# A change to a kernel

A Trainium2 kernel in raw Bass. Each change is traced through the code before it is run; then its result is given, and at the end why.

## The inputs

From the reference program:

~~~python
kernel_name = 'mk_gnn_ffn_d2_gnn_r8_62f190'
~~~

The reference program's inputs, by name, type and shape:

~~~text
x: float32 [6250, 256]
src: int32 [100000]
dst: int32 [100000]
edge_attr_256: float32 [100000, 256]
L0_gnn_W_f: float32 [256, 128]
L0_gnn_a_src_f: float32 [4, 32]
L0_gnn_a_dst_f: float32 [4, 32]
L0_gnn_b_f: float32 [128]
L0_gnn_W_b: float32 [256, 128]
L0_gnn_a_src_b: float32 [4, 32]
L0_gnn_a_dst_b: float32 [4, 32]
L0_gnn_b_b: float32 [128]
L0_gnn_W_fuse: float32 [256, 256]
L0_gnn_b_fuse: float32 [256]
L0_gnn_gamma: float32 [256]
L0_gnn_beta: float32 [256]
L0_gnn_run_mean: float32 [256]
L0_gnn_run_var: float32 [256]
L0_ffn_Wg: float32 [256, 8]
L0_ffn_bg: float32 [8]
L0_ffn_W1: float32 [8, 256, 512]
L0_ffn_b1: float32 [8, 512]
L0_ffn_W2: float32 [8, 512, 256]
L0_ffn_b2: float32 [8, 256]
L1_gnn_Wq: float32 [256, 256]
L1_gnn_bq: float32 [256]
L1_gnn_Wk: float32 [256, 256]
L1_gnn_bk: float32 [256]
L1_gnn_Wv: float32 [256, 256]
L1_gnn_bv: float32 [256]
L1_gnn_We: float32 [256, 256]
L1_gnn_Ws: float32 [256, 256]
L1_gnn_bs: float32 [256]
L1_ffn_W_fx: float32 [256, 512]
L1_ffn_b_fx: float32 [512]
L1_ffn_W_x: float32 [256, 512]
L1_ffn_b_x: float32 [512]
L1_ffn_W_slice: float32 [64, 64]
L1_ffn_b_slice: float32 [64]
L1_ffn_W_q: float32 [64, 64]
L1_ffn_W_k: float32 [64, 64]
L1_ffn_W_v: float32 [64, 64]
L1_ffn_W_out: float32 [512, 256]
L1_ffn_b_out: float32 [256]
L1_ffn_temperature: float32 [1, 8, 1, 1]
~~~

## The kernel

This version passes the check below. Parts that the changes do not touch are left out, as marked.

~~~python
import concourse.bass as bass
from concourse import mybir
from contextlib import ExitStack
FP32 = mybir.dt.float32
BF16 = mybir.dt.bfloat16
I32 = mybir.dt.int32
ALU = mybir.AluOpType
ACT = mybir.ActivationFunctionType
AX = mybir.AxisListType
P = 128
N, D = 6250, 256
E = 100000
NI = -(-N // P)
NG, GT = 7, 7
assert NG * GT == NI
B = 8
T = 784
EP = P * T
NBLK = T // B
LO = 64
KEYS = P * LO
H, C = 8, 32
DEN, MX = H * C, H * C + H
SW = H * C + 2 * H
TW = 136
BIG = 1.0e30
LN_EPS = BN_EPS = 1e-5
EXP = 8
HID = 512
class Chip:
    def semaphores(self, phase, prefix):
        made = []
        def semaphore(name):
            made.append(self.nc.alloc_semaphore(prefix + name))
            return made[-1]
        def clear():
            self.nc.clear_and_free_semaphores(made)
# ... lines 38 to 43 stand in the diff
    return v[lo:lo + n].rearrange("(a n) -> a n", a=1).to_broadcast([P, n])
def layernorm_stats(c, v, w, x_of, n, sqrt_in, sqrt_out, turn):
    for j in range(n):
        c.nc.vector.bn_stats(w["stats"][:, j, :], x_of(j))
    v.drain()
    for j in range(n):
# ... lines 50 to 55 left out
def constants(c):
    nc = c.nc
    with ExitStack() as s:
        made = s.enter_context(nc.semaphore("const_made"))
        got = s.enter_context(nc.semaphore("x_loaded"))
        zero = s.enter_context(nc.semaphore("pad_zeroed"))
        block = s.enter_context(nc.Block())
        @block.gpsimd
        def _(pool):
# ... lines 65 to 68 left out
            nc.gpsimd.affine_select(out=c.ident[:], in_=c.ident[:], compare_op=ALU.not_equal, fill=1.0,
                                    base=0, pattern=[[-1, P]], channel_multiplier=1)
            nc.gpsimd.affine_select(out=c.tri[:], in_=c.tri[:], compare_op=ALU.is_gt, fill=0.0,
                                    base=0, pattern=[[-1, P]], channel_multiplier=1)
            nc.gpsimd.affine_select(out=c.triT[:], in_=c.triT[:], compare_op=ALU.is_gt, fill=0.0,
                                    base=0, pattern=[[1, P]], channel_multiplier=-1)
            nc.gpsimd.iota(c.cols[:], [[1, P]], base=0, channel_multiplier=0,
                           allow_small_or_imprecise_dtypes=True)
            pool.drain()
            nc.gpsimd.memset(c.one[:], 1.0)
            nc.gpsimd.memset(c.zrow[:], 0.0).then_inc(made, 1)
        @block.vector
        def _(v):
            nc.vector.memset(c.x[96:128, :], 0.0).then_inc(zero, 1)
            v.wait_ge(made, 1)
            nc.vector.tensor_copy(c.identb[:], c.ident[:])
            nc.vector.tensor_copy(c.colsb[:], c.cols[:])
            v.drain()
        @block.sync
        def _(sp):
# ... lines 89 to 98 stand in the diff
        sb = lambda n, shape, dt=FP32: s.enter_context(nc.sbuf_tensor(n, shape, dt))
        sem = lambda n: s.enter_context(nc.semaphore(n))
        pb = lambda n: s.enter_context(nc.psum_tensor(n, [P, 512], FP32))
        W = sb("t_W", [P, 2, 2 * TW])
        av = sb("t_av", [P, 4, 4])
        WT = sb("t_WT", [P, 2, 2, P])
# ... lines 105 to 107 left out
        row = sb("t_row", [P, 2, GT, TW])
        psT = [pb("t_psT0"), pb("t_psT1")]
        psO = [pb("t_psO0"), pb("t_psO1")]
        loaded, zeroed, wt, wtc, wa, ready = (sem("t_" + n) for n in ("ld", "z", "wt", "wtc", "wa", "rdy"))
        vin, root, xr, tr, tc, mm, oc, st = (sem("t_" + n) for n in ("vin", "root", "xr", "tr", "tc", "mm", "oc", "st"))
        block = s.enter_context(nc.Block())
        names = [("L0_gnn_a_src_f", 0), ("L0_gnn_a_dst_f", 1), ("L0_gnn_a_src_b", 2), ("L0_gnn_a_dst_b", 3)]
        @block.sync
        def _(sp):
            for d, name in enumerate(("L0_gnn_W_f", "L0_gnn_W_b")):
                sp.dma_start(W[:, :, d * TW:d * TW + P], A[name].rearrange("(k p) c -> p k c", p=P)).then_inc(loaded, 16)
            sp.wait_ge(zeroed, 1)
            for name, at in names:
                for h in range(4):
                    sp.dma_start(av[h * 32:(h + 1) * 32, at, h:h + 1],
                                 A[name][h:h + 1, :].rearrange("a c -> c a")).then_inc(loaded, 16)
            with sp.Fori(0, NG) as g:
                sp.wait_ge(oc, (g + 1) * GT)
                sp.wait_ge(loaded, 16 * 18)
                for d, tab in enumerate((c.t1, c.t2)):
                    sp.dma_start(tab.rearrange("(p i) w -> p (i w)", i=NI)[:, bass.ds(g * (GT * TW), GT * TW)],
                                 row[:, d, :, :]).then_inc(st, 16)
            sp.wait_ge(st, 32 * NG)
        @block.vector
        def _(v):
            nc.vector.memset(av[:], 0.0).then_inc(zeroed, 1)
            with v.Fori(0, NG) as g:
                layernorm_stats(c, v, w, lambda j: c.x[:, bass.ds((g * GT + j) * D, D)], GT, vin, root, g + 1)
                for j in range(GT):
                    nc.vector.tensor_scalar(xln[:, j, :], c.x[:, bass.ds((g * GT + j) * D, D)], w["mv"][:, j, 0:1],
                                            w["rstd"][:, j:j + 1], ALU.subtract, ALU.mult).then_inc(xr, 1)
                v.wait_ge(tr, (g + 1) * GT)
        @block.scalar
        def _(act):
# ... lines 142 to 152 left out
            with act.Fori(0, NG) as g:
                act.wait_ge(vin, g + 1)
                nc.scalar.activation(w["rstd"][:], w["rstd"][:], ACT.Sqrt).then_inc(root, 1)
                for j in range(GT):
                    act.wait_ge(tr, g * GT + j + 1)
                    nc.scalar.activation(xT[:, :, j * P:(j + 1) * P],
                                         psT[j % 2][:, 0:2 * P].rearrange("p (k n) -> p k n", k=2),
                                         ACT.Copy).then_inc(tc, 1)
                for j in range(GT):
                    act.wait_ge(mm, g * GT + j + 1)
                    nc.scalar.activation(row[:, :, j, :], psO[j % 2][:, 0:2 * TW].rearrange("p (d w) -> p d w", d=2),
                                         ACT.Copy).then_inc(oc, 1)
                act.wait_ge(st, (g + 1) * 32)
        @block.tensor
        def _(pe):
# ... lines 168 to 181 left out
            with pe.Fori(0, NG) as g:
                for j in range(GT):
# ... lines 184 to 186 left out
                    for k in range(2):
                        last = nc.tensor.transpose(psT[j % 2][:, k * P:(k + 1) * P], xln[:, j, k * P:(k + 1) * P], c.ident[:])
                    last.then_inc(tr, 1)
                for j in range(GT):
                    pe.wait_ge(tc, g * GT + j + 1)
                    if j >= 2:
                        pe.wait_ge(oc, g * GT + j - 1)
                    for k in range(2):
                        last = nc.tensor.matmul(psO[j % 2][:, 0:2 * TW], xT[:, k, j * P:(j + 1) * P], W[:, k, :],
# ... lines 196 to 407 stand in the diff
        sb = lambda n, shape, dt=FP32: s.enter_context(nc.sbuf_tensor(n, shape, dt))
        sem = c.semaphores(s, "a_")
        startn = sb("a_start", [P, 2, NI], I32)
        logit = sb("a_logit", [P, 2, NI, 4])
        idx = sb("a_idx", [P, 2, GT], I32)
        rows = sb("a_rows", [P, 2, GT, 4])
        val = sb("a_val", [P, 2, T, 4])
        first = sb("a_first", [P, 2, TW])
        ld, rl, sc, fg, vl, chunk = (sem(n) for n in ("ld", "rl", "sc", "fg", "vl", "chunk"))
        block = s.enter_context(nc.Block())
        @block.sync
        def _(sp):
            for d, (tab, rec) in enumerate(((c.t1, c.rec_d), (c.t2, c.rec_s))):
                sp.dma_start(c.rec[:, d, :, :], rec.rearrange("(p t) w -> p t w", p=P)).then_inc(rl, 16)
                sp.dma_start(startn[:, d, :], c.ends[d][0][0:NI * P].rearrange("(p i) -> p i", i=NI)).then_inc(ld, 16)
                sp.dma_start(logit[:, d, :, :], tab.rearrange("(p i) w -> p i w", i=NI)[:, :, 132:136]).then_inc(ld, 16)
            sp.wait_ge(sc, NG * 2 * GT * 16)
            for d, st in enumerate((c.st_f, c.st_b)):
                sp.dma_start(val[:, d, :, :], st[0:EP, :].rearrange("(p t) w -> p t w", p=P)).then_inc(vl, 16)
            sp.wait_ge(vl, 32)
        @block.gpsimd
        def _(pool):
# ... lines 430 to 441 left out
            for d, (tab, col) in enumerate(((c.t1, 0), (c.t2, 1))):
                pool.indirect_dma_start(first[:, d, :], None, tab,
                                        bass.IndirectOffsetOnAxis(ap=c.rec[:, d, 0, col:col + 1], axis=0)).then_inc(fg, 16)
# ... lines 445 to 463 left out
def edge_pass(c, layer):
    nc, A = c.nc, c.A
    U = 2
    B1 = B + 1
    state = c.state[layer]
    with ExitStack() as s:
        sb = lambda n, shape, dt=FP32: s.enter_context(nc.sbuf_tensor(f"e{layer}_{n}", shape, dt))
        sem = c.semaphores(s, f"e{layer}_")
        pb = lambda n: s.enter_context(nc.psum_tensor(f"e{layer}_{n}", [P, 512], FP32))
# ... lines 473 to 475 left out
        else:
            kv, q, ea = sb("kv", [P, U, B, 512]), sb("q", [P, U, B, D]), sb("ea", [P, U, B, D])
# ... lines 478 to 480 left out
            psT = [pb(f"psT{n}") for n in range(4)]
# ... lines 482 to 490 left out
        ld, gat0, gat1, eg0, eg1, used, exd, cwd, dnd, std, act_st, so0, so1, free, dump, tp, tcp, ep, ed = (
            sem(n) for n in ("ld", "gat0", "gat1", "eg0", "eg1", "used", "exd", "cwd", "dnd", "std", "acts", "so0",
                             "so1", "free", "dump", "tp", "tcp", "ep", "ed"))
        gat, eg, so = [gat0, gat1], [eg0, eg1], [so0, so1]
        block = s.enter_context(nc.Block())
        ngat = 2 * B * 16
        @block.sync
        def _(sp):
# ... lines 499 to 504 left out
            with sp.Fori(0, NBLK // U) as i:
                for u in range(U):
                    blk = i * U + u
# ... lines 508 to 515 left out
        def _(pool):
            pool.sem_inc(used, U)
            with pool.Fori(0, NBLK // U) as i:
                for u in range(U):
                    blk = i * U + u
# ... lines 521 to 538 left out
        def _(v):
# ... lines 540 to 549 left out
            with v.Fori(0, NBLK // U) as i:
                for u in range(U):
                    blk = i * U + u
# ... lines 553 to 665 left out
    hd = H // nd
    wd = hd * C
    with ExitStack() as s:
        sb = lambda n, shape, dt=FP32: s.enter_context(nc.sbuf_tensor(f"j{layer}_{n}", shape, dt))
        sem = c.semaphores(s, f"j{layer}_")
        pb = lambda n: s.enter_context(nc.psum_tensor(f"j{layer}_{n}", [P, 512], FP32))
        nxt = sb("nxt", [P, nd], I32)
        last, opened, key, first, before = (sb(n, [P, nd]) for n in ("last", "open", "key", "first", "before"))
        same, pen = sb("same", [P, nd, P]), sb("pen", [P, nd, P])
        junk = sb("junk", [P, nd, P])
# ... lines 676 to 678 left out
        psK = [pb("psK0"), pb("psK1")]
        psM = [pb("psM0"), pb("psM1")]
        psG = [pb("psG0"), pb("psG1")]
        nz, nl, kd, kr, mr, xd, fd, sd, gd = (sem(n) for n in ("nz", "nl", "kd", "kr", "mr", "xd", "fd", "sd", "gd"))
        block = s.enter_context(nc.Block())
        @block.sync
        def _(sp):
            sp.wait_ge(nz, 1)
            for d, rec in enumerate((c.rec_d, c.rec_s)[0:nd]):
                with nc.allow_non_contiguous_dma("one word of each partition's first record"):
                    sp.dma_start(nxt[0:P - 1, d:d + 1],
                                 rec.rearrange("(p t) w -> p t w", t=T)[1:P, 0, d:d + 1]).then_inc(nl, 16)
            sp.wait_ge(nl, 16 * nd)
# ... lines 692 to 744 left out
        def _(act):
            act.wait_ge(xd, 1)
            nc.scalar.activation(fac[:], fac[:], ACT.Exp).then_inc(fd, 1)
# ... lines 748 to 762 left out
    nc, A = c.nc, c.A
    nd = 2 if layer == 0 else 1
    hd = H // nd
# ... lines 766 to 769 left out
        sb = lambda n, shape, dt=FP32: s.enter_context(nc.sbuf_tensor(f"c{layer}_{n}", shape, dt))
        sem = c.semaphores(s, f"c{layer}_")
        pb = lambda n: s.enter_context(nc.psum_tensor(f"c{layer}_{n}", [P, 512], FP32))
# ... lines 773 to 776 left out
        oh = sb("oh", [P, nd, GT, P])
# ... lines 778 to 785 left out
        num, tmp = sb("num", [P, GT, D]), sb("tmp", [P, GT, D])
        psC = [pb("psC0"), pb("psC1")]
        ld, gat, tl, ohd, cm, ccd, xd, fd, used, tr, tc, mm, fs = (sem(n) for n in (
            "ld", "gat", "tl", "ohd", "cm", "ccd", "xd", "fd", "used", "tr", "tc", "mm", "fs"))
# ... lines 790 to 796 left out
        block = s.enter_context(nc.Block())
# ... lines 798 to 987 left out
def experts(c):
    nc, A = c.nc, c.A
    HC = HID // P
    halves = ((0, 4), (4, 3))
    with ExitStack() as s:
        sb = lambda n, shape, dt=FP32: s.enter_context(nc.sbuf_tensor("m_" + n, shape, dt))
        sem = c.semaphores(s, "m_")
        pb = lambda n: s.enter_context(nc.psum_tensor("m_" + n, [P, 512], FP32))
# ... lines 996 to 1001 left out
        gate, rank, mask = sb("gate", [P, GT, EXP]), sb("rank", [P, GT, EXP]), sb("mask", [P, GT, EXP])
# ... lines 1003 to 1006 left out
        psH = [pb(f"psH{n}") for n in range(HC)]
# ... lines 1008 to 1010 left out
        block = s.enter_context(nc.Block())
# ... lines 1012 to 1024 left out
        def _(pool):
            nc.gpsimd.memset(lower[:], 1.0)
            pool.drain()
            nc.gpsimd.affine_select(out=lower[:], in_=lower[:], compare_op=ALU.is_gt, fill=0.0, base=0,
                                    pattern=[[1, EXP], [-1, EXP]], channel_multiplier=0).then_inc(lw, 1)
# ... lines 1030 to 1131 left out
    nc, A = c.nc, c.A
    with ExitStack() as s:
        sb = lambda n, shape, dt=FP32: s.enter_context(nc.sbuf_tensor("q_" + n, shape, dt))
        sem = c.semaphores(s, "q_")
        pb = lambda n: s.enter_context(nc.psum_tensor("q_" + n, [P, 512], FP32))
# ... lines 1137 to 1140 left out
        psT = [pb("psT0"), pb("psT1")]
# ... lines 1142 to 1144 left out
        block = s.enter_context(nc.Block())
        @block.sync
        def _(sp):
            for n, (wn, bn) in enumerate((("Wq", "bq"), ("Wk", "bk"), ("Wv", "bv"), ("Ws", "bs"))):
                sp.dma_start(wall[:, :, n * D:(n + 1) * D], A["L1_gnn_" + wn].rearrange("(k p) n -> p k n", p=P)).then_inc(ld, 16)
                sp.dma_start(ball[:, n * D:(n + 1) * D], row_bcast(A["L1_gnn_" + bn], 0, D)).then_inc(ld, 16)
            with sp.Fori(0, NG) as g:
                sp.wait_ge(rows, g + 1)
                sp.dma_start(c.q.rearrange("(p i) w -> p (i w)", i=NI)[:, bass.ds(g * (GT * D), GT * D)], qrow[:]).then_inc(st, 16)
                sp.dma_start(c.kv.rearrange("(p i) w -> p (i w)", i=NI)[:, bass.ds(g * (2 * GT * D), 2 * GT * D)],
                             kvrow[:]).then_inc(st, 16)
            sp.wait_ge(st, 32 * NG)
# ... lines 1157 to 1176 left out
        def _(act):
            with act.Fori(0, NG) as g:
                root_and_copies(c, act, w, g, vin, root, tr, tc, psT, xT)
# ... lines 1180 to 1198 left out
        block = s.enter_context(nc.Block())
        @block.sync
        def _(sp):
            sp.dma_start(c.rec[:, 0, :, :], c.rec_d.rearrange("(p t) w -> p t w", p=P)).then_inc(rl, 16)
            sp.wait_ge(rl, 16)
        @block.vector
        def _(v):
            v.wait_ge(rl, 16)
            k = c.rec[:, 0, :, 0]
            nc.vector.memset(c.sep[:, 0, 0:1], 0.0)
            nc.vector.tensor_tensor(c.sep[:, 0, 1:T], k[:, 1:T], k[:, 0:T - 1], ALU.is_equal)
            v.drain()
            nc.vector.tensor_scalar(c.sep[:], c.sep[:], 1.0, BIG, ALU.subtract, ALU.mult)
            v.drain()
SH, SG, SC = 8, 64, 64
SQ = SH * SG // P
def slice_attention(c):
    nc, A = c.nc, c.A
    ones = D
    XW = D + 1
    with ExitStack() as s:
        sb = lambda n, shape, dt=FP32: s.enter_context(nc.sbuf_tensor("f_" + n, shape, dt))
        sem = c.semaphores(s, "f_")
# ... lines 1222 to 1266 left out
            def _(act):
                act.wait_ge(t1, 1)
                for q in range(4):
                    last = nc.scalar.activation(wxT[:, 2 * q:2 * q + 2, :, :].rearrange("p a b c -> p (a b c)"),
                                                psA[q][0:SC, :], ACT.Copy)
                last.then_inc(t1c, 1)
# ... lines 1273 to 1293 left out
        with ExitStack() as s2:
# ... lines 1295 to 1298 left out
            pb2 = lambda n: s2.enter_context(nc.psum_tensor("f2_" + n, [P, 512], FP32))
# ... lines 1300 to 1307 left out
            def _(sp):
                with sp.Fori(0, NG) as g:
                    sp.wait_ge(wrc, (g + 1) * GT)
                    sp.dma_start(c.wT[:, bass.ds(g * (SQ * GT * P), SQ * GT * P)], wtT[:]).then_inc(st, 16)
                sp.wait_ge(st, 16 * NG)
            @block.gpsimd
            def _(pool):
                nc.gpsimd.iota(real[:], [[1, NI]], base=0, channel_multiplier=NI,
                               allow_small_or_imprecise_dtypes=True).then_inc(ri, 1)
# ... lines 1317 to 1349 left out
            def _(act):
                with act.Fori(0, NG) as g:
                    root_and_copies(c, act, w, g, vin, root, tr, tc, psT, xT)
                    act.wait_ge(ex, g + 1)
                    nc.scalar.activation(flat(wt[:]), flat(wt[:]), ACT.Exp).then_inc(exd, 1)
                    for j in range(GT):
                        act.wait_ge(wr, g * GT + j + 1)
                        nc.scalar.activation(wtT[:, :, j * P:(j + 1) * P],
                                             psT[j % 2][:, :].rearrange("p (q n) -> p q n", q=SQ), ACT.Copy).then_inc(wrc, 1)
                    act.wait_ge(st, (g + 1) * 16)
# ... lines 1360 to 1389 left out
        with ExitStack() as s3:
# ... lines 1391 to 1407 left out
            def _(sp):
                for half in range(2):
                    sp.dma_start(sh[:].rearrange("g (q b) w -> g q b w", b=2)[:, :, half, :],
                                 sums[half * SG:(half + 1) * SG, :, :]).then_inc(mv, 16)
                sp.wait_ge(mv, 32)
                sp.wait_ge(back, 9)
                for half in range(2):
                    sp.dma_start(ow[half * SG:(half + 1) * SG, :, :],
                                 owh[:].rearrange("g (q b) w -> g q b w", b=2)[:, :, half, :]).then_inc(fin, 16)
                sp.wait_ge(fin, 32)
# ... lines 1418 to 1458 left out
            def _(act):
                act.wait_ge(back, 5)
                nc.scalar.activation(f3(at[:]), f3(at[:]), ACT.Exp).then_inc(mv, 1)
            @block.vector
            def _(v):
# ... lines 1464 to 1488 left out
                tt(at[:], h3(ps[7][0:SG, :]), hsc(mx[:]), ALU.subtract).then_inc(back, 1)
# ... lines 1490 to 1504 left out
        with ExitStack() as s4:
            wtT = s4.enter_context(nc.sbuf_tensor("f4_wtT", [P, 2, SQ, GT * P], FP32))
            psO = [s4.enter_context(nc.psum_tensor(f"f4_psO{n}", [P, 512], FP32)) for n in range(GT)]
            lw0, lw1, mmd, od, so = (sem("4" + n) for n in ("lw0", "lw1", "mm", "od", "so"))
            lw = [lw0, lw1]
            block = s4.enter_context(nc.Block())
            @block.sync
            def _(sp):
                for g in range(NG):
                    if g >= 2:
                        sp.wait_ge(mmd, g - 1)
# ... lines 1516 to 1524 stand in the diff
                    pe.wait_ge(lw[g % 2], 16 * (g // 2 + 1))
                    if g:
                        pe.wait_ge(od, g)
                    for j in range(GT):
                        for q in range(SQ):
                            last = nc.tensor.matmul(psO[j][:, 0:D], wtT[:, g % 2, q, j * P:(j + 1) * P], ow[:, q, :],
# ... lines 1531 to 1544 left out
def build(nc, A, out):
    c = Chip()
    c.nc, c.A, c.out = nc, A, out
    dram = lambda n, shape, dt=FP32: nc.dram_tensor(n, shape, dt).ap()
    c.t1, c.t2 = dram("t1", (NI * P, TW)), dram("t2", (NI * P, TW))
    c.rec_d, c.rec_s = dram("rec_d", (EP, 4), I32), dram("rec_s", (EP, 4), I32)
# ... lines 1551 to 1556 stand in the diff
        sb = lambda n, shape, dt=FP32: s.enter_context(nc.sbuf_tensor(n, shape, dt))
        c.x = sb("x", [P, NI * D])
        c.ident, c.tri, c.triT, c.cols = (sb(n, [P, P]) for n in ("ident", "tri", "triT", "cols"))
        c.identb, c.colsb = sb("identb", [P, P], BF16), sb("colsb", [P, P], BF16)
# ... lines 1561 to 1566 stand in the diff
        sort_edges(c)
        edges = s.enter_context(ExitStack())
        se = lambda n, shape, dt=FP32: edges.enter_context(nc.sbuf_tensor(n, shape, dt))
        c.rec, c.sep, c.ar = se("rec", [P, 2, T, 4], I32), se("sep", [P, 2, T]), se("ar", [P, T, 8])
        targets_logits(c)
# ... lines 1572 to 1579 left out
        c.rec, c.sep = se("rec1", [P, 1, T, 4], I32), se("sep1", [P, 1, T])
# ... lines 1581 to 1611 left out
~~~

## The check

Each version is built for the chip and then run in the instruction-level simulator with its race detector on. The run must end, and the outputs must be finite and agree with the reference within bounds. A version can fail by a data race, a semaphore race, a deadlock, NaN or inf, wrong values, a read of memory that it has not written, or a refusal by the build. The simulator fills memory that was never written with NaN and refuses most reads of bytes that still belong to an earlier tile. The race detector takes semaphore waits and drains, with what follows from them, as order. Queue order serves between TensorE's matmuls and transposes, except in the row-tile case below; on another engine it does not order a compute instruction's write after an earlier compute instruction's read, whatever the distance. It also counts as data races, when nothing orders them, two engines on one PSUM bank and 32-partition quadrant, reads included; two matmuls from different row tiles of one tiling mode into one bank and quadrant; and two Pool instructions in which different Q7 cores both read or both write the same 16 partitions, the cores being counted from each operand's start partition. A wait on an engine's compute instruction covers its earlier compute instructions. Most reads of SBUF or PSUM bytes last written under another tensor's name are refused, padding included.

## Change 1, to the kernel above

~~~diff
--- before.py
+++ after.py
@@ -38,6 +38,8 @@
             self.nc.all_engine_barrier()
         phase.callback(clear)
         return semaphore
+    def flag_on(self, eng):
+        return eng.value_load(self.flag[0:1, 0:1], min_val=0, max_val=EP)
     def alone(self, eng):
         eng.sem_inc(self.placed, 1)
 def row_bcast(v, lo, n):
@@ -89,10 +91,11 @@
             x = c.A["x"]
             full = (P - 1) * NI
             sp.wait_ge(zero, 1)
-            sp.dma_start(c.x[0:P - 1, :], x[0:full, :].rearrange("(p i) d -> p (i d)", i=NI)).then_inc(got, 16)
+            for p0, p1 in slices_of(0, P - 1):
+                sp.dma_start(c.x[p0:p1, :], x[p0 * NI:p1 * NI, :].rearrange("(p i) d -> p (i d)", i=NI)).then_inc(got, 16)
             sp.dma_start(c.x[P - 1:P, 0:(N - full) * D],
                          x[full:N, :].rearrange("(p i) d -> p (i d)", p=1)).then_inc(got, 16)
-            sp.wait_ge(got, 32)
+            sp.wait_ge(got, 48)
 def layer0_tables(c):
     nc, A = c.nc, c.A
     with ExitStack() as s:
@@ -196,212 +199,268 @@
                                                 start=(k == 0), stop=(k == 1))
                     last.then_inc(mm, 1)
                 pe.wait_ge(oc, (g + 1) * GT)
+def slices_of(p0, p1):
+    return [(p0, 112), (112, p1)]
 def sort_edges(c):
     nc, A = c.nc, c.A
     U = 2
     with ExitStack() as s:
         sb = lambda n, shape, dt=FP32: s.enter_context(nc.sbuf_tensor(n, shape, dt))
-        sem = c.semaphores(s, "s_")
-        pb = lambda n, shape=(P, 512), dt=FP32: s.enter_context(nc.psum_tensor(n, list(shape), dt))
         key = sb("s_key", [P, 2, T], I32)
-        dig = sb("s_dig", [P, 2, 2, T], I32)
-        eid = sb("s_eid", [P, T], I32)
+        dig = sb("s_dig", [P, 2, 2, T + B], I32)
+        rec = sb("s_rec", [P, T, 4], I32)
         oh = sb("s_oh", [P, U, 2, B, P], BF16)
         ol = sb("s_ol", [P, U, 2, B, LO], BF16)
-        keyf = sb("s_kf", [P, U, 2, B])
-        oht = sb("s_oht", [P, 4, P])
-        tab = sb("s_tab", [P, 4, LO])
-        junk = sb("s_junk", [P, P])
-        junk1, junk2 = sb("s_junk1", [P, 2 * B, P], BF16), sb("s_junk2", [P, 2 * B, LO], BF16)
-        rank = sb("s_rank", [P, U, 2, 2, B])
-        posf = sb("s_posf", [P, 2, B])
-        pos = sb("s_pos", [P, U, 2, B], I32)
-        rec = sb("s_rec", [P, U, B, 4], I32)
-        hist, base, tmp = sb("s_hist", [P, 2, LO]), sb("s_base", [P, 2, LO]), sb("s_tmp", [P, LO])
-        tot, offs = sb("s_tot", [P, 2]), sb("s_offs", [P, 2])
-        nid = sb("s_nid", [P, LO])
-        ends = sb("s_ends", [P, 2, 2, LO], I32)
-        psT = [pb(f"s_psT{k}", (P, 1024), BF16) for k in range(2)]
-        psK = [pb(f"s_psK{k}") for k in range(2)]
-        psH = [pb(f"s_psH{k}") for k in range(2)]
-        psR = [pb(f"s_psR{k}") for k in range(2)]
-        kz, kld, made1, used1, hd, hc, off, offc, bd = (sem(n) for n in ("kz", "kld", "m1", "u1", "hd", "hc", "off", "offc", "bd"))
-        made2, tp, tpc, kr, eqd, tbc, lk, lkd, hu, pd, sct0, sct1, rz, wr = (sem(n) for n in (
-            "m2", "tp", "tpc", "kr", "eqd", "tbc", "lk", "lkd", "hu", "pd", "sct0", "sct1", "rz", "wr"))
-        sct = [sct0, sct1]
-        recs_free, ids = sem("recs_free"), sem("ids")
-        block = s.enter_context(nc.Block())
+        base = sb("s_base", [P, 2, LO])
         full = (P - 1) * T
-        def one_hots(v, t0, u):
-            for k in range(2):
-                nc.vector.tensor_tensor(oh[:, u, k, :, :], c.colsb[:, :].unsqueeze(1).to_broadcast([P, B, P]),
-                                        dig[:, k, 0, bass.ds(t0, B)].unsqueeze(2).to_broadcast([P, B, P]), ALU.is_equal)
-                last = nc.vector.tensor_tensor(ol[:, u, k, :, :], c.colsb[:, 0:LO].unsqueeze(1).to_broadcast([P, B, LO]),
-                                               dig[:, k, 1, bass.ds(t0, B)].unsqueeze(2).to_broadcast([P, B, LO]), ALU.is_equal)
-            return last
-        @block.sync
-        def _(sp):
-            sp.wait_ge(kz, 1)
-            for k, name in enumerate(("dst", "src")):
-                a = A[name]
-                sp.dma_start(key[0:P - 1, k, :], a[0:full].rearrange("(p t) -> p t", t=T)).then_inc(kld, 16)
-                sp.dma_start(key[P - 1:P, k, 0:E - full], a[full:E].rearrange("(p t) -> p t", p=1)).then_inc(kld, 16)
-            for a in (c.st_f, c.st_b):
-                sp.dma_start(a[0:EP, :].rearrange("(p t) w -> p (t w)", p=P), c.zrow[:]).then_inc(rz, 16)
-            sp.wait_ge(rz, 32)
-            sp.wait_ge(bd, 1)
-            for k in range(2):
-                for q in range(2):
-                    sp.dma_start(c.ends[k][q].rearrange("(p l) -> p l", l=LO), ends[:, k, q, :]).then_inc(wr, 16)
-            sp.wait_ge(wr, 64)
-            sp.sem_inc(recs_free, U)
-            with sp.Fori(0, NBLK // U) as i:
-                for u in range(U):
-                    sp.wait_ge(sct[u], (i + 1) * (16 * 2 * B))
-                    sp.sem_inc(recs_free, 1)
-        @block.vector
-        def _(v):
-            nc.vector.memset(key[:], N).then_inc(kz, 1)
-            v.wait_ge(kld, 64)
-            nc.vector.tensor_scalar(dig[:, :, 0, :], key[:], 6, None, ALU.logical_shift_right)
-            nc.vector.tensor_scalar(dig[:, :, 1, :], key[:], LO - 1, None, ALU.bitwise_and)
-            v.drain()
-            v.sem_inc(used1, U)
-            with v.Fori(0, NBLK // U) as i:
-                for u in range(U):
-                    v.wait_ge(used1, i * U + u + 1)
-                    one_hots(v, (i * U + u) * B, u).then_inc(made1, 1)
-            v.wait_ge(ids, 1)
-            v.wait_ge(hd, 1)
-            for k in range(2):
-                nc.vector.tensor_copy(hist[:, k, :], psH[k][:, 0:LO])
-            v.drain()
-            for k in range(2):
-                nc.vector.tensor_reduce(tot[:, k:k + 1], hist[:, k, :], AX.X, ALU.add)
-            v.drain()
-            nc.vector.tensor_copy(junk[:, 0:2], tot[:]).then_inc(hc, 1)
-            v.wait_ge(off, 1)
-            nc.vector.tensor_copy(offs[:], psR[0][:, 0:2])
-            v.drain()
-            nc.vector.memset(tmp[:], 0.0)
-            v.drain()
-            for k in range(2):
-                nc.vector.tensor_tensor_scan(base[:, k, :], hist[:, k, :], tmp[:], offs[:, k:k + 1], ALU.add, ALU.add)
-            v.drain()
-            for k in range(2):
-                nc.vector.tensor_scalar(tmp[:], hist[:, k, :], 0.5, None, ALU.is_ge)
-                nc.vector.tensor_scalar(junk[:, 0:LO], base[:, k, :], -1.0 - EP, None, ALU.add)
-                nc.vector.tensor_tensor(base[:, k, :], base[:, k, :], hist[:, k, :], ALU.subtract)
-                v.drain()
-                nc.vector.tensor_tensor(junk[:, 0:LO], junk[:, 0:LO], tmp[:], ALU.mult)
-                nc.vector.tensor_tensor(junk[:, LO:2 * LO], base[:, k, :], nid[:], ALU.subtract)
-                v.drain()
-                nc.vector.tensor_scalar(ends[:, k, 1, :], junk[:, 0:LO], float(EP), None, ALU.add)
-                nc.vector.tensor_tensor(junk[:, LO:2 * LO], junk[:, LO:2 * LO], tmp[:], ALU.mult)
-                v.drain()
-                nc.vector.tensor_tensor(ends[:, k, 0, :], junk[:, LO:2 * LO], nid[:], ALU.add)
-                v.drain()
-            nc.vector.tensor_copy(tmp[:], base[:, 0, :]).then_inc(bd, 1)
-            with v.Fori(0, NBLK // U) as i:
-                for u in range(U):
-                    blk = i * U + u
-                    v.wait_ge(hu, (blk + 1) * 2 * B)
-                    nc.vector.tensor_copy(keyf[:, u, :, :], key[:, :, bass.ds(blk * B, B)])
-                    one_hots(v, blk * B, u).then_inc(made2, 1)
-                    v.drain()
-                    for j in range(B):
+        def one_hots(t0, u, k):
+            nc.vector.tensor_tensor(oh[:, u, k, :, :], c.colsb[:, :].unsqueeze(1).to_broadcast([P, B, P]),
+                                    dig[:, k, 0, bass.ds(t0, B)].unsqueeze(2).to_broadcast([P, B, P]), ALU.is_equal)
+            return nc.vector.tensor_tensor(ol[:, u, k, :, :], c.colsb[:, 0:LO].unsqueeze(1).to_broadcast([P, B, LO]),
+                                           dig[:, k, 1, bass.ds(t0, B)].unsqueeze(2).to_broadcast([P, B, LO]), ALU.is_equal)
+        with ExitStack() as s1:
+            sb1 = lambda n, shape, dt=FP32: s1.enter_context(nc.sbuf_tensor(n, shape, dt))
+            sem = c.semaphores(s1, "h_")
+            pb = lambda n: s1.enter_context(nc.psum_tensor(n, [P, 512], FP32))
+            nxt = sb1("h_nxt", [P, 1], I32)
+            down = sb1("h_down", [P, T])
+            viol = sb1("h_viol", [P, 2])
+            hist, tmp = sb1("h_hist", [P, 2, LO]), sb1("h_tmp", [P, LO])
+            junk, tot, offs = sb1("h_junk", [P, P]), sb1("h_tot", [P, 2]), sb1("h_offs", [P, 2])
+            nid = sb1("h_nid", [P, LO])
+            ends = sb1("h_ends", [P, 2, 2, LO], I32)
+            psH = [pb("h_psH0"), pb("h_psH1")]
+            psR, psV = pb("h_psR"), pb("h_psV")
+            kz, kld, made, used, hd, hc, off, bd, rz, wr, ids, rd, rw, vs, vd = (sem(n) for n in (
+                "kz", "kld", "made", "used", "hd", "hc", "off", "bd", "rz", "wr", "ids", "rd", "rw", "vs", "vd"))
+            block = s1.enter_context(nc.Block())
+            @block.sync
+            def _(sp):
+                sp.wait_ge(kz, 1)
+                for k, name in enumerate(("dst", "src")):
+                    a = A[name]
+                    for p0, p1 in slices_of(0, P - 1):
+                        sp.dma_start(key[p0:p1, k, :], a[p0 * T:p1 * T].rearrange("(p t) -> p t", t=T)).then_inc(kld, 16)
+                    sp.dma_start(key[P - 1:P, k, 0:E - full], a[full:E].rearrange("(p t) -> p t", p=1)).then_inc(kld, 16)
+                with nc.allow_non_contiguous_dma("one word per partition"):
+                    sp.dma_start(nxt[0:P - 1, :], A["dst"][T - 0:T + (P - 2) * T + 1:T].rearrange("(p a) -> p a", a=1)).then_inc(kld, 16)
+                ea = A["edge_attr_256"]
+                sp.dma_start(c.ea_tail[0:E - 112 * T, :].rearrange("(a n) w -> a (n w)", a=16),
+                             ea[112 * T:E, :].rearrange("(a n) w -> a (n w)", a=16)).then_inc(rz, 16)
+                sp.dma_start(c.ea_tail[E - 112 * T:16 * T, :].rearrange("(a n) w -> a (n w)", a=16),
+                             ea[0:EP - E, :].rearrange("(a n) w -> a (n w)", a=16)).then_inc(rz, 16)
+                for a in (c.st_f, c.st_b):
+                    sp.dma_start(a[0:EP, :].rearrange("(p t) w -> p (t w)", p=P), c.zrow[:]).then_inc(rz, 16)
+                sp.wait_ge(rd, 1)
+                sp.dma_start(c.rec_d.rearrange("(p t) w -> p t w", p=P), rec[:]).then_inc(rw, 16)
+                sp.wait_ge(bd, 1)
+                for k in range(2):
+                    for q in range(2):
+                        sp.dma_start(c.ends[k][q].rearrange("(p l) -> p l", l=LO), ends[:, k, q, :]).then_inc(wr, 16)
+                sp.wait_ge(wr, 64)
+                sp.wait_ge(rw, 16)
+                sp.wait_ge(rz, 64)
+            @block.vector
+            def _(v):
+                nc.vector.memset(key[:], N)
+                nc.vector.memset(nxt[:], N).then_inc(kz, 1)
+                nc.vector.memset(dig[:, :, :, T:T + B], 0)
+                v.wait_ge(kld, 112)
+                nc.vector.tensor_scalar(dig[:, :, 0, 0:T], key[:], 6, None, ALU.logical_shift_right)
+                nc.vector.tensor_scalar(dig[:, :, 1, 0:T], key[:], LO - 1, None, ALU.bitwise_and)
+                v.drain()
+                v.sem_inc(used, U)
+                with v.Fori(0, NBLK // U) as i:
+                    for u in range(U):
+                        v.wait_ge(used, i * U + u + 1)
+                        one_hots((i * U + u) * B, u, 0)
+                        one_hots((i * U + u) * B, u, 1).then_inc(made, 1)
+                nc.vector.tensor_tensor(down[:, 1:T], key[:, 0, 1:T], key[:, 0, 0:T - 1], ALU.is_lt)
+                nc.vector.tensor_tensor(down[:, 0:1], nxt[:], key[:, 0, T - 1:T], ALU.is_lt)
+                v.drain()
+                nc.vector.tensor_reduce(viol[:, 0:1], down[:], AX.X, ALU.add)
+                v.wait_ge(ids, 1)
+                nc.vector.tensor_copy(rec[:, :, 0:2], key[:].rearrange("p k t -> p t k")).then_inc(rd, 1)
+                v.drain()
+                nc.vector.tensor_copy(viol[:, 1:2], viol[:, 0:1]).then_inc(vs, 1)
+                v.wait_ge(hd, 1)
+                for k in range(2):
+                    nc.vector.tensor_copy(hist[:, k, :], psH[k][:, 0:LO])
+                nc.vector.tensor_copy(c.flag[:], psV[:, 0:1])
+                v.drain()
+                for k in range(2):
+                    nc.vector.tensor_reduce(tot[:, k:k + 1], hist[:, k, :], AX.X, ALU.add)
+                v.drain()
+                nc.vector.tensor_copy(junk[:, 0:2], tot[:]).then_inc(hc, 1)
+                v.wait_ge(off, 1)
+                nc.vector.tensor_copy(offs[:], psR[:, 0:2])
+                nc.vector.memset(tmp[:], 0.0)
+                v.drain()
+                for k in range(2):
+                    nc.vector.tensor_tensor_scan(base[:, k, :], hist[:, k, :], tmp[:], offs[:, k:k + 1], ALU.add, ALU.add)
+                v.drain()
+                for k in range(2):
+                    nc.vector.tensor_scalar(tmp[:], hist[:, k, :], 0.5, None, ALU.is_ge)
+                    nc.vector.tensor_scalar(junk[:, 0:LO], base[:, k, :], -1.0 - EP, None, ALU.add)
+                    v.drain()
+                    nc.vector.tensor_tensor(base[:, k, :], base[:, k, :], hist[:, k, :], ALU.subtract)
+                    nc.vector.tensor_tensor(junk[:, 0:LO], junk[:, 0:LO], tmp[:], ALU.mult)
+                    v.drain()
+                    nc.vector.tensor_tensor(junk[:, LO:2 * LO], base[:, k, :], nid[:], ALU.subtract)
+                    nc.vector.tensor_scalar(ends[:, k, 1, :], junk[:, 0:LO], float(EP), None, ALU.add)
+                    v.drain()
+                    nc.vector.tensor_tensor(junk[:, LO:2 * LO], junk[:, LO:2 * LO], tmp[:], ALU.mult)
+                    v.drain()
+                    nc.vector.tensor_tensor(ends[:, k, 0, :], junk[:, LO:2 * LO], nid[:], ALU.add)
+                    v.drain()
+                nc.vector.tensor_copy(tmp[:], base[:, 0, :]).then_inc(bd, 1)
+            @block.tensor
+            def _(pe):
+                for k in range(2):
+                    nc.tensor.matmul(psH[k][:, 0:LO], c.zrow[:, 0:P], c.zrow[:, 0:LO], start=True, stop=False)
+                with pe.Fori(0, NBLK // U) as i:
+                    for u in range(U):
+                        pe.wait_ge(made, i * U + u + 1)
                         for k in range(2):
-                            n = 2 * j + k
-                            v.wait_ge(kr, blk * 2 * B + n + 1)
-                            nc.vector.scalar_tensor_tensor(out=junk1[:, n, :], in0=psK[k][:, 0:P], scalar=keyf[:, u, k, j:j + 1],
-                                                           in1=c.tri[:], op0=ALU.is_equal, op1=ALU.mult,
-                                                           accum_out=rank[:, u, k, 0, j:j + 1]).then_inc(eqd, 1)
-                            v.wait_ge(lk, blk * 2 * B + n + 1)
-                            nc.vector.scalar_tensor_tensor(out=junk2[:, n, :], in0=psR[k][:, 0:LO], scalar=1.0,
-                                                           in1=ol[:, u, k, j, :], op0=ALU.mult, op1=ALU.mult,
-                                                           accum_out=rank[:, u, k, 1, j:j + 1]).then_inc(lkd, 1)
-                    v.drain()
-                    nc.vector.tensor_tensor(posf[:], rank[:, u, :, 0, :], rank[:, u, :, 1, :], ALU.add)
-                    v.drain()
-                    v.wait_ge(recs_free, blk + 1)
-                    nc.vector.tensor_copy(pos[:, u, :, :], posf[:])
-                    nc.vector.tensor_copy(rec[:, u, :, 0:2], key[:, :, bass.ds(blk * B, B)].rearrange("p k t -> p t k"))
-                    nc.vector.tensor_copy(rec[:, u, :, 2], eid[:, bass.ds(blk * B, B)]).then_inc(pd, 1)
-        @block.scalar
-        def _(act):
-            act.wait_ge(bd, 1)
-            with act.Fori(0, NBLK // U) as i:
-                for u in range(U):
-                    blk = i * U + u
-                    for j in range(B):
-                        for k in range(2):
-                            n = 2 * j + k
-                            r = n % 4
-                            act.wait_ge(tp, blk * 2 * B + n + 1)
-                            nc.scalar.activation(oht[:, r, :], psT[k][:, 0:P], ACT.Copy).then_inc(tpc, 1)
-                            act.wait_ge(hu, (blk + U) * 2 * B + n - 1)
-                            nc.scalar.activation(tab[:, r, :], psH[k][:, 0:LO], ACT.Copy).then_inc(tbc, 1)
-        @block.tensor
-        def _(pe):
-            for k in range(2):
-                nc.tensor.matmul(psH[k][:, 0:LO], c.zrow[:, 0:P], c.zrow[:, 0:LO], start=True, stop=False)
-            with pe.Fori(0, NBLK // U) as i:
-                for u in range(U):
-                    pe.wait_ge(made1, i * U + u + 1)
-                    for k in range(2):
-                        for j in range(B):
-                            last = nc.tensor.matmul(psH[k][:, 0:LO], oh[:, u, k, j, :], ol[:, u, k, j, :], start=False, stop=False)
-                    last.then_inc(used1, 1)
-            for k in range(2):
-                last = nc.tensor.matmul(psH[k][:, 0:LO], c.zrow[:, 0:P], c.zrow[:, 0:LO], start=False, stop=True)
-            last.then_inc(hd, 1)
-            pe.wait_ge(hc, 1)
-            nc.tensor.matmul(psR[0][:, 0:2], c.triT[:], tot[:], start=True, stop=True).then_inc(off, 1)
-            pe.wait_ge(bd, 1)
-            for k in range(2):
-                last = nc.tensor.matmul(psH[k][:, 0:LO], c.ident[:], base[:, k, :], start=True, stop=True)
-            last.then_inc(hu, 2 * U * B)
-            pe.sem_inc(eqd, 2)
-            pe.sem_inc(lkd, 2)
-            pe.sem_inc(tpc, 2)
-            with pe.Fori(0, NBLK // U) as i:
-                for u in range(U):
-                    blk = i * U + u
-                    pe.wait_ge(made2, blk + 1)
-                    for j in range(B):
-                        for k in range(2):
-                            n = 2 * j + k
-                            r = n % 4
-                            pe.wait_ge(tpc, blk * 2 * B + n + 1)
-                            nc.tensor.transpose(psT[k][:, 0:P], oh[:, u, k, j, :], c.identb[:]).then_inc(tp, 1)
-                            pe.wait_ge(eqd, blk * 2 * B + n + 1)
-                            nc.tensor.matmul(psK[k][:, 0:P], keyf[:, u, k, j:j + 1].to_broadcast([P, P]), c.ident[:],
-                                             start=True, stop=True).then_inc(kr, 1)
-                            pe.wait_ge(tbc, blk * 2 * B + n + 1)
-                            pe.wait_ge(lkd, blk * 2 * B + n + 1)
-                            nc.tensor.matmul(psR[k][:, 0:LO], oht[:, r, :], tab[:, r, :], start=True, stop=True).then_inc(lk, 1)
-                            last = nc.tensor.matmul(psH[k][:, 0:LO], oh[:, u, k, j, :], ol[:, u, k, j, :],
-                                                    start=False, stop=True, skip_group_check=True)
-                            last.then_inc(hu, 1)
-        @block.gpsimd
-        def _(pool):
-            nc.gpsimd.iota(eid[:], [[1, T]], base=0, channel_multiplier=T)
-            nc.gpsimd.iota(nid[:], [[1, LO]], base=EP, channel_multiplier=LO, allow_small_or_imprecise_dtypes=True)
-            nc.gpsimd.memset(rec[:], 0)
-            pool.drain()
-            nc.gpsimd.tensor_scalar(eid[:], eid[:], E - 1, None, ALU.min).then_inc(ids, 1)
-            pool.drain()
-            pool.wait_ge(kz, 1)
-            with pool.Fori(0, NBLK // U) as i:
-                for u in range(U):
-                    pool.wait_ge(pd, i * U + u + 1)
-                    c.alone(pool)
-                    for j in range(B):
-                        for k, a in enumerate((c.rec_d, c.rec_s)):
-                            pool.indirect_dma_start(a, bass.IndirectOffsetOnAxis(ap=pos[:, u, k, j:j + 1], axis=0),
-                                                    rec[:, u, j, :], None).then_inc(sct[u], 16)
-            for u in range(U):
-                pool.wait_ge(sct[u], 16 * 2 * B * (NBLK // U))
+                            for j in range(B):
+                                last = nc.tensor.matmul(psH[k][:, 0:LO], oh[:, u, k, j, :], ol[:, u, k, j, :],
+                                                        start=False, stop=False)
+                        last.then_inc(used, 1)
+                pe.wait_ge(vs, 1)
+                nc.tensor.matmul(psV[:, 0:1], c.one[:, 0:1].to_broadcast([P, P]), viol[:, 1:2], start=True, stop=True)
+                for k in range(2):
+                    last = nc.tensor.matmul(psH[k][:, 0:LO], c.zrow[:, 0:P], c.zrow[:, 0:LO], start=False, stop=True)
+                last.then_inc(hd, 1)
+                pe.wait_ge(hc, 1)
+                nc.tensor.matmul(psR[:, 0:2], c.triT[:], tot[:], start=True, stop=True).then_inc(off, 1)
+            @block.gpsimd
+            def _(pool):
+                nc.gpsimd.iota(rec[:, :, 2], [[1, T]], base=0, channel_multiplier=T)
+                nc.gpsimd.iota(nid[:], [[1, LO]], base=EP, channel_multiplier=LO, allow_small_or_imprecise_dtypes=True)
+                nc.gpsimd.memset(rec[:, :, 3], 0)
+                pool.drain()
+                nc.gpsimd.tensor_scalar(rec[:, :, 2], rec[:, :, 2], E - 1, None, ALU.min).then_inc(ids, 1)
+        def rank_pass(k, rec_out, only_if_unsorted):
+            with ExitStack() as s2:
+                sb2 = lambda n, shape, dt=FP32: s2.enter_context(nc.sbuf_tensor(f"s{k}_{n}", shape, dt))
+                sem = c.semaphores(s2, f"s{k}_")
+                pb = lambda n, shape=(P, 512), dt=FP32: s2.enter_context(nc.psum_tensor(f"s{k}_{n}", list(shape), dt))
+                keyf = sb2("kf", [P, U, B])
+                oht = sb2("oht", [P, U, B, P])
+                tab = sb2("tab", [P, B, LO])
+                junk = sb2("junk", [P, B, P], BF16)
+                hit = sb2("hit", [P, B, LO])
+                rank = sb2("rank", [P, 2, B])
+                pos = sb2("pos", [P, U, B], I32)
+                row = sb2("row", [P, U, B, 4], I32)
+                psT = [pb(f"psT{u}", (P, 1024), BF16) for u in range(U)]
+                psK = [pb(f"psK{q}") for q in range(2)]
+                psR = [pb(f"psR{u}") for u in range(U)]
+                psH = pb("psH")
+                made, tp, tpc, kr, eqd, tbc, lk, lkd, hu, pd, sct0, sct1, rows_free = (sem(n) for n in (
+                    "made", "tp", "tpc", "kr", "eqd", "tbc", "lk", "lkd", "hu", "pd", "sct0", "sct1", "rows_free"))
+                sct = [sct0, sct1]
+                block = s2.enter_context(nc.Block())
+                def when(eng):
+                    if not only_if_unsorted:
+                        return ExitStack()
+                    return eng.If(c.flag_on(eng) > 0)
+                @block.sync
+                def _(sp):
+                    with when(sp):
+                        sp.sem_inc(rows_free, U)
+                        with sp.Fori(0, NBLK // U) as i:
+                            for u in range(U):
+                                sp.wait_ge(sct[u], (i + 1) * (16 * B))
+                                sp.sem_inc(rows_free, 1)
+                @block.vector
+                def _(v):
+                    with when(v):
+                        nc.vector.tensor_copy(keyf[:, 0, :], key[:, k, 0:B])
+                        one_hots(0, 0, k).then_inc(made, 1)
+                        with v.Fori(0, NBLK // U) as i:
+                            for u in range(U):
+                                blk = i * U + u
+                                v.wait_ge(hu, (blk + U) * B)
+                                nc.vector.tensor_copy(keyf[:, 1 - u, :], dig[:, k, 0, bass.ds((blk + 1) * B, B)])
+                                v.drain()
+                                nc.vector.scalar_tensor_tensor(out=keyf[:, 1 - u, :], in0=keyf[:, 1 - u, :], scalar=float(LO),
+                                                               in1=dig[:, k, 1, bass.ds((blk + 1) * B, B)],
+                                                               op0=ALU.mult, op1=ALU.add)
+                                one_hots((blk + 1) * B, 1 - u, k).then_inc(made, 1)
+                                for j in range(B):
+                                    if j % 4 == 0:
+                                        v.wait_ge(kr, blk * 2 + j // 4 + 1)
+                                    last = nc.vector.scalar_tensor_tensor(
+                                        out=junk[:, j, :], in0=psK[j // 4][:, (j % 4) * P:(j % 4 + 1) * P],
+                                        scalar=keyf[:, u, j:j + 1], in1=c.tri[:], op0=ALU.is_equal, op1=ALU.mult,
+                                        accum_out=rank[:, 0, j:j + 1])
+                                    if j % 4 == 3:
+                                        last.then_inc(eqd, 1)
+                                v.wait_ge(lk, blk + 1)
+                                nc.vector.tensor_tensor(hit[:], psR[u][:, :].rearrange("p (j l) -> p j l", l=LO),
+                                                        ol[:, u, k, :, :], ALU.mult).then_inc(lkd, 1)
+                                v.drain()
+                                nc.vector.tensor_reduce(rank[:, 1, :], hit[:], AX.X, ALU.add)
+                                v.drain()
+                                v.wait_ge(rows_free, blk + 1)
+                                nc.vector.tensor_tensor(pos[:, u, :], rank[:, 0, :], rank[:, 1, :], ALU.add)
+                                nc.vector.tensor_copy(row[:, u, :, :], rec[:, bass.ds(blk * B, B), :]).then_inc(pd, 1)
+                @block.scalar
+                def _(act):
+                    with when(act):
+                        with act.Fori(0, NBLK // U) as i:
+                            for u in range(U):
+                                blk = i * U + u
+                                act.wait_ge(tp, blk + 1)
+                                nc.scalar.activation(oht[:, u, :, :].rearrange("p j n -> p (j n)"), psT[u][:, :],
+                                                     ACT.Copy).then_inc(tpc, 1)
+                                for j in range(B):
+                                    act.wait_ge(hu, (blk + U) * B + j)
+                                    nc.scalar.activation(tab[:, j, :], psH[:, 0:LO], ACT.Copy).then_inc(tbc, 1)
+                @block.tensor
+                def _(pe):
+                    with when(pe):
+                        nc.tensor.matmul(psH[:, 0:LO], c.ident[:], base[:, k, :], start=True, stop=True).then_inc(hu, U * B)
+                        pe.sem_inc(eqd, 2)
+                        pe.sem_inc(lkd, U)
+                        with pe.Fori(0, NBLK // U) as i:
+                            for u in range(U):
+                                blk = i * U + u
+                                pe.wait_ge(made, blk + 1)
+                                for j in range(B):
+                                    last = nc.tensor.transpose(psT[u][:, j * P:(j + 1) * P], oh[:, u, k, j, :], c.identb[:])
+                                last.then_inc(tp, 1)
+                                for q in range(2):
+                                    pe.wait_ge(eqd, blk * 2 + q + 1)
+                                    for j in range(4 * q, 4 * q + 4):
+                                        last = nc.tensor.matmul(psK[q][:, (j % 4) * P:(j % 4 + 1) * P],
+                                                                keyf[:, u, j:j + 1].to_broadcast([P, P]), c.ident[:],
+                                                                start=True, stop=True)
+                                    last.then_inc(kr, 1)
+                                pe.wait_ge(lkd, blk + 1)
+                                for j in range(B):
+                                    pe.wait_ge(tbc, blk * B + j + 1)
+                                    last = nc.tensor.matmul(psR[u][:, j * LO:(j + 1) * LO], oht[:, u, j, :], tab[:, j, :],
+                                                            start=True, stop=True)
+                                    if j == B - 1:
+                                        last.then_inc(lk, 1)
+                                    nc.tensor.matmul(psH[:, 0:LO], oh[:, u, k, j, :], ol[:, u, k, j, :],
+                                                     start=False, stop=True, skip_group_check=True).then_inc(hu, 1)
+                @block.gpsimd
+                def _(pool):
+                    with when(pool):
+                        with pool.Fori(0, NBLK // U) as i:
+                            for u in range(U):
+                                pool.wait_ge(pd, i * U + u + 1)
+                                c.alone(pool)
+                                for j in range(B):
+                                    pool.indirect_dma_start(rec_out, bass.IndirectOffsetOnAxis(ap=pos[:, u, j:j + 1], axis=0),
+                                                            row[:, u, j, :], None).then_inc(sct[u], 16)
+                        for u in range(U):
+                            pool.wait_ge(sct[u], 16 * B * (NBLK // U))
+        rank_pass(1, c.rec_s, False)
+        rank_pass(0, c.rec_d, True)
 def targets_logits(c):
     nc = c.nc
     with ExitStack() as s:
@@ -1516,9 +1575,10 @@
                     sp.dma_start(wtT[:, g % 2, :, :], c.wT[:, g * SQ * GT * P:(g + 1) * SQ * GT * P]).then_inc(lw[g % 2], 16)
                 sp.wait_ge(od, NG)
                 full = (P - 1) * NI
-                sp.dma_start(c.out[0:full, :].rearrange("(p i) d -> p (i d)", i=NI), c.x[0:P - 1, :]).then_inc(so, 16)
+                for p0, p1 in slices_of(0, P - 1):
+                    sp.dma_start(c.out[p0 * NI:p1 * NI, :].rearrange("(p i) d -> p (i d)", i=NI), c.x[p0:p1, :]).then_inc(so, 16)
                 sp.dma_start(c.out[full:N, :].rearrange("(p i) d -> p (i d)", p=1), c.x[P - 1:P, 0:(N - full) * D]).then_inc(so, 16)
-                sp.wait_ge(so, 32)
+                sp.wait_ge(so, 48)
             @block.tensor
             def _(pe):
                 for g in range(NG):
@@ -1551,6 +1611,7 @@
     c.ends = [[dram(f"{w}_{k}", (KEYS,), I32) for w in ("start", "end")] for k in ("d", "s")]
     c.st_f, c.st_b = dram("st_f", (EP + KEYS, 4)), dram("st_b", (EP + KEYS, 4))
     c.state = [dram("state0", (EP + 1, SW)), dram("state1", (EP + 1, SW))]
+    c.ea_tail = dram("ea_tail", (16 * T, D))
     c.wT = dram("wT", (P, SQ * NI * P))
     c.kv, c.q = dram("kv", (NI * P, 512)), dram("q", (NI * P, D))
     with ExitStack() as s:
@@ -1561,6 +1622,7 @@
         c.zrow, c.one = sb("zrow", [P, T * 4]), sb("one", [P, 1])
         c.tail = sb("tail", [P, SW])
         c.carry, c.fkey = sb("carry", [P, 2 * 137]), sb("fkey", [P, 2])
+        c.flag = sb("flag", [P, 1], I32)
         c.placed = s.enter_context(nc.semaphore("placed"))
         constants(c)
         layer0_tables(c)
~~~

### Trace

1. Hunks in order.
   - `flag_on` loads `c.flag[0:1, 0:1]` into a register.
   - `constants` splits the x load in two; `got` is now 48.
   - `sort_edges` becomes a histogram block (h_ names, psH x2, psR, psV) and `rank_pass`, run for k=1 always and for k=0 under an `If`.
   - The output store is split; `so` is now 48.
   - `c.ea_tail` (DRAM) and `c.flag` (SBUF) are added.

2. x and out slices. `slices_of(0, 127)` gives (0,112),(112,127). With the tail DMA that is three DMAs and 48. Row 127*49 = 6223 matches `full`. Both counts agree.

3. Key loading. Each k has two slices and a tail, six DMAs, plus `nxt`: 7*16 = 112, as waited. The nxt slice runs from 784 to 99568 in steps of 784, which is 127 elements for 127 partitions; the last index is under 100000. Partition 127 keeps N from the memset before `kz`. Both memsets precede the DMAs because `kz` sits on the second.

4. ea_tail. E-112*T = 12192 = 16*762; the rest is 352 = 16*22, equal to EP-E; the end is 12544 = 16*T. `rz` receives two of these and two zrow stores, 64, as waited. No printed line reads the buffer.

5. Is `rec` complete before its store? Pool writes columns 2 and 3, with a drain before the `min` that raises `ids`. DVE waits `ids`, writes columns 0:2 and raises `rd`, and sync waits `rd`. `rec_d` is stored and `rw` waited inside this block, ahead of any k=0 scatter. The two writes to rec_d are ordered.

6. Flag. `down` covers 1:T and column 0 with no gap. Drain, reduce, drain, copy to viol[:,1], `vs`. PE waits `vs`, multiplies by broadcast ones into psV, and `hd` sits on a later matmul. DVE copies at most 100352, exact in fp32, into int32. Every row of psV holds the total, so each engine loads the same value. The readers are in a later block, behind `all_engine_barrier` in `clear`.

7. Base computation. The k loop has a drain between each producer and consumer: junk then multiply, base then subtract nid, ends last. `tmp` is rewritten for k=1 after drains that follow its last read. psR is read after `off`. Closed.

8. PSUM in `rank_pass`. psT is 1024 bf16 = 2 KiB, one bank each; 2+2+2+1 = 7 banks of 8. psK holds 4*128 fp32, psR 8*64 fp32. Does each `start=True` in a shared bank destroy its neighbours? The Trainium skill's PSUM page says only the bits are cleared, not the data, and none of these groups accumulates. psH, which does accumulate, sits alone in its bank; only the base matmul starts it.

9. hu and the one-hot slots. The base matmul adds 16. DVE at blk 0 waits 16 and fills slot 1. At blk 1 it waits 24, which is the eighth psH matmul of blk 0, and refills slot 0. PE's reads of keyf and oh slot 0 are that one or earlier instructions. DVE's own reads of keyf[:,0] and ol[:,0] in blk 0 lie before the drain after `hit`. At blk 97 it waits 99*8 = 792 = 16+97*8, reached; it reads dig columns 784:792, which the histogram block set to 0, inside T+B = 792. The extra `made` is never awaited.

10. Key rebuild. keyf takes digit 0, drain, then times 64 plus digit 1: 97*64+42 = 6250 is exact. `made` is on a later DVE instruction, so it covers keyf. The first block's keyf is a plain copy, and the drain in trip 0 precedes its use as a scalar.

11. psK. PE waits eqd >= 2*blk+q+1 with 2 preset. Blk 0 passes at 1 and 2; blk 1, q=0 needs 3, raised at j=3 of DVE's blk 0. DVE waits kr 2*blk+1 and 2*blk+2. Writer and reader never share a bank.

12. `tpc` is raised but nobody waits on it. Does PE read oht early? The psR matmul waits tbc >= blk*8+j+1, raised by an ACT copy issued after the oht copy; a wait on a compute instruction covers earlier compute instructions of its engine. The same wait orders the psT reuse in blk+2. oht[:,u] is rewritten after ACT waited hu values past block blk-2. Closed by the tbc line.

13. tab and psH. ACT at blk 0, j=1 waits hu 17, PE's j=0 update; PE updates j only after tbc j+1. In blk 1, tab[0] is rewritten after hu 24, past the blk 0 psR matmul that read it. psH reads and writes alternate strictly.

14. psR. PE waits lkd >= blk+1 with 2 preset; blk 2 needs 3, DVE's blk 0 read. DVE waits lk, raised at j=7, so no write to that bank is in flight.

15. rank, pos, row. `pos` reads rank without a closing drain; the next write of rank[:,0] comes after the drain that follows the keyf copy. pos[:,u] is rewritten after rows_free 3, which sync raises at sct0 >= 128, all eight scatters of blk 0. Pool's final wait is 128*49 = 6272, equal to the sum. The sct counts cannot mix trips, because pd of blk 2 requires that rows_free.

16. Cycle check at blk b. DVE needs PE's b-1; PE's b-1 needs made b (DVE's trip b-2), eqd and lkd from earlier trips, and tbc from ACT, which needs only tp and hu. No cycle. Sync, Pool and the rest take the same `If` branch.

17. Values. Position = base plus earlier columns plus tri count, the same formula as before. If dst is sorted, rec in edge order is already grouped by dst, with pads at N last and `ends` unchanged. The left-out consumers take grouping from keys and ends in the lines that show.

18. Space. The s_ tensors total 44,288 bytes and a rank pass about 15 KiB, next to 50,176 for x; far from the limit.

19. Forecast. The riskiest access is PE's read of oht without `tpc`, closed by `pe.wait_ge(tbc, blk * B + j + 1)`. Next is the register load and `If` on five engines, whose builder behaviour is not shown. No fault stands, so a pass is expected.

Verdict before the run: it passes the check (chance of passing: 77 in 100).

### Result

The version passed the check.

## Why change 1 passed

A near version failed with a data race:

~~~text
RaceCondition: Single-core race (core 0)
WRITE(s_oh) without proper synchronization with prior op READ(s_oh) which is PE instruction #1815, but this WRITE is only synchronized with PE instructions through #1814.
Prior Instruction I-972 :  PE Matmult out=[dt.float32@s1_psH_set:[[512, 128], [1, 64]]] in=[dt.bfloat16@s_ol_set+960:[[2048, 128], [1, 64]], dt.bfloat16@s_oh_set+1920:[[4096, 128], [1, 128]]] start_tensor_calc=False stop_tensor_calc=True tile_size=(128, 128) tile_position=(0, 0)  update:S[s1_hu]++1
[cut]
~~~

From that version to this one:

~~~diff
--- before.py
+++ after.py
@@ -382,5 +382,5 @@
                             for u in range(U):
                                 blk = i * U + u
-                                v.wait_ge(hu, (blk + 1) * B)
+                                v.wait_ge(hu, (blk + U) * B)
                                 nc.vector.tensor_copy(keyf[:, 1 - u, :], dig[:, k, 0, bass.ds((blk + 1) * B, B)])
                                 v.drain()
~~~

The easiest place to break is the refill of the one-hot slots in `rank_pass`. DVE fills slot `1 - u` one block ahead, while PE may still be reading the previous block there. In the passing version `v.wait_ge(hu, (blk + U) * B)` holds it back. The base matmul presets `hu` to 16 and each block adds 8, so at blk 1 the wait is 24, which only the j = 7 psH matmul of blk 0 reaches.

With `(blk + 1) * B` the wait at blk 1 is 16, met by the preset alone. DVE had earlier waited `lk`, raised by the j = 7 psR matmul, so PE was covered up to that instruction, likely #1814. The psH matmul issued next is #1815. The message's offsets confirm this reader: `s_oh` +1920 = 1024 + 896 and `s_ol` +960 = 512 + 448, which is slot 0, k = 1, j = 7. The write is likely the slot 0 `one_hots` at blk 1.

The rule is the checker's, in the message: a write needs order after the prior read on another engine. It also follows from the Trainium skill's account of engines that synchronize only through semaphores.

The trace in hindsight. The forecast was right. Step 9 decided it: it names the wait of 24 at blk 1, the eighth psH matmul of blk 0 and the refill of slot 0, which is exactly the order the near version lost. Its last trip also recounts: 99*8 = 792 = 16 + 97*8. The result settles step 19's doubt that the build accepts the register load and the `If`. Whether the run took the unsorted branch is not shown. Step 17 rested partly on left-out consumers. Chip behaviour: not run.

To carry over. When a producer fills a double-buffered slot one block ahead, subtract the semaphore's preset and check that the wait reaches the last reader of that slot. Here a wait on `lk` fell one PE instruction short.
